# A change to a kernel

A Trainium2 kernel in raw Bass. Each change is traced through the code before it is run; then its result is given, and at the end why.

## The inputs

The reference program's inputs, by name, type and shape:

~~~text
x: float32 [32, 64, 1024]
itok_B_78_3631: int32 [32]
itok_B_0_23: int32 [32]
L0_cond_log_dt: float32 [64]
L0_cond_C: float32 [64, 64, 2]
L0_cond_log_A_real: float32 [64, 64]
L0_cond_A_imag: float32 [64, 64]
L0_cond_D: float32 [64]
L1_cond_W: float32 [1024, 1024]
L1_cond_b: float32 [1024]
L1_cond_lora_As: float32 [32, 1024, 16]
L1_cond_lora_Bs: float32 [32, 16, 1024]
~~~

## The kernel

This version passes the check below. Parts that the changes do not touch are left out, as marked.

~~~python
from contextlib import ExitStack
import concourse.bass as bass
from concourse import mybir
ALU = mybir.AluOpType
ACT = mybir.ActivationFunctionType
AX_X = mybir.AxisListType.X
F32 = mybir.dt.float32
F32R = mybir.dt.float32r
I32 = mybir.dt.int32
P = 128
B, H, L = 32, 64, 1024
N = 64
Q = 128
ND = L // Q
G = 8
NG = H // G
R = 16
SLOTS = 32
NT = B // 2
# ... lines 20 to 25 stand in the diff
    0, 129, 257, 385, 449, 450, 451, 459, 483, 611, 613)
def constants():
# ... lines 28 to 30 left out
    c[:, C_J:C_J + NJ] = np.arange(NJ)
# ... lines 32 to 43 left out
def conv_then_lora(nc, xT, par, dvec, lens, slots, wT, bias2, loraA, loraB, consts, out):
    kpad = nc.dram_tensor("kpad", [2, G, 2 * Q], F32, kind="Internal").ap()
    with ExitStack() as ctx:
        def sb(name, shape, dt=F32, stack=ctx):
            return stack.enter_context(nc.sbuf_tensor(name, shape, dt))
        def sem(name):
            return ctx.enter_context(nc.semaphore(name))
        x = sb("x", [P, H, ND * B])
        w_hi = sb("w_hi", [P, ND, L], F32R)
        w_lo = sb("w_lo", [P, ND, L], F32R)
        cst = sb("cst", [P, C_END])
        slot_ids = sb("slot_ids", [1, B], I32)
# ... lines 56 to 62 stand in the diff
        exps = [sb(f"exps{u}", [P, G, NJ], stack=one) for u in range(2)]
        exps_rev = sb("exps_rev", [P, G, Q], stack=one)
        vin = sb("vin", [P, G, P], stack=one)
        rot = sb("rot", [P, G, 2, N], stack=one)
        hank = sb("hank", [P, G, Q], stack=one)
        toep = [sb(f"toep{u}", [P, G, Q], stack=one) for u in range(2)]
        st = [sb(f"st{u}", [P, G, ND - 1, B], stack=one) for u in range(2)]
        sa = sb("sa", [P, G, B], stack=one)
        sx = sb("sx", [P, G, B], stack=one)
        ym = [sb(f"ym{u}", [P, 2, ND * B], stack=one) for u in range(2)]
        prm = exps[1][:].rearrange("p g j -> p (g j)")[:, 0:5 * H].rearrange("p (k h) -> p k h", k=5)
        freq = sb("freq", [P, H + G], stack=one)
        lam_own = sb("lam_own", [P, H], stack=one)
        lam_cross = sb("lam_cross", [P, H], stack=one)
        coef = sb("coef", [P, H, 2], stack=one)
        mask = sb("mask", [P, ND, B], stack=one)
        len_sb = sb("len_sb", [P, B], I32, stack=one)
        d_sb = sb("d_sb", [G, NG], stack=one)
        kcol = sb("kcol", [P, G], stack=one)
        krow = sb("krow", [G, Q], stack=one)
        zero = hank[0:2 * G, 0, :]
        one.close()
        two = ExitStack()
        a_raw = [sb(f"a_raw{u}", [P, 2, P], stack=two) for u in range(2)]
        b_raw = [sb(f"b_raw{u}", [2 * R, L], stack=two) for u in range(2)]
        a_hi = [sb(f"a_hi{u}", [P, ND, 2 * R], F32R, stack=two) for u in range(2)]
        a_lo = [sb(f"a_lo{u}", [P, ND, 2 * R], F32R, stack=two) for u in range(2)]
        xs_hi = [sb(f"xs_hi{u}", [P, ND, P], F32R, stack=two) for u in range(2)]
        xs_lo = [sb(f"xs_lo{u}", [P, ND, P], F32R, stack=two) for u in range(2)]
        KB = 3 * 32 + 2
        b_stk = [sb(f"b_stk{u}", [KB, L], F32R, stack=two) for u in range(2)]
        h_stk = [sb(f"h_stk{u}", [KB, P], F32R, stack=two) for u in range(2)]
        h_f32 = sb("h_f32", [2 * R, P], stack=two)
        bias = sb("bias", [KB, L], stack=two)
        bias_t = sb("bias_t", [KB, L], stack=two)
        res = [sb(f"res{u}", [P, L], stack=two) for u in range(2)]
        two.close()
# ... lines 100 to 105 stand in the diff
        zeros_made = sem("zeros_made")
        zeros_stored = sem("zeros_stored")
        k_stored = sem("k_stored")
        hankel_in = sem("hankel_in")
# ... lines 110 to 115 stand in the diff
        turn_ready = sem("turn_ready")
        whole_ready = sem("whole_ready")
        frac_ready = sem("frac_ready")
        sin_ready = sem("sin_ready")
        modes_ready = sem("modes_ready")
        mag_ready = sem("mag_ready")
        coef_ready = sem("coef_ready")
        rot_ready = sem("rot_ready")
        exps_ready = sem("exps_ready")
        rev_ready = sem("rev_ready")
        v_made = sem("v_made")
        v_ready = sem("v_ready")
        u_ready = sem("u_ready")
        kcol_ready = sem("kcol_ready")
# ... lines 130 to 135 stand in the diff
        w_eye = sem("w_eye")
        w_hi_ready = sem("w_hi_ready")
        w_lo_ready = sem("w_lo_ready")
        in_a = [sem(f"in_a{u}") for u in range(2)]
        in_b = [sem(f"in_b{u}") for u in range(2)]
        in_bias = sem("in_bias")
# ... lines 142 to 147 left out
        h_ready = sem("h_ready")
        h_step = sem("h_step")
# ... lines 150 to 156 stand in the diff
        block = ctx.enter_context(nc.Block())
        @block.sync
        def _(sp):
            def load_x(g, u):
                sp.dma_start(x[:, bass.ds(g * G, G), :], xT[:, bass.ds(g * G, G), :]).then_inc(in_x[u], 16)
            def load_w(g):
                sp.dma_start(w_raw[:], wT[:, bass.ds(g, 1), :].rearrange("p c o -> p (c o)")).then_inc(in_w, 16)
            def hankel(q, u, first=False):
                sp.wait_ge(krow_ready, q * 2 + 2)
                sp.dma_start(kpad[u, :, Q:2 * Q], krow[:]).then_inc(k_stored, 16)
                sp.wait_ge(k_stored, q * 16 + 16)
                if not first:
# ... lines 169 to 184 stand in the diff
                if more_x:
                    sp.wait_ge(in_x[u], i * 16 + 16)
                    load_x(g + 2, u)
                hankel(g + 1, 1 - u)
                sp.wait_ge(w_lo_ready, g + 1)
                load_w(g + 1)
            with sp.Fori(0, 3) as i:
# ... lines 192 to 194 left out
            def load_ab(t, u):
                for k in range(2):
                    s = sp.value_load(slot_ids[0:1, bass.ds(t * 2 + k, 1)], min_val=0, max_val=SLOTS - 1)
                    sp.dma_start(a_raw[u][:, k, :],
                                 A_DRAM[bass.ds(s, 1)].rearrange("s p f -> (s p) f")).then_inc(in_a[u], 16)
                    sp.dma_start(b_raw[u][R * k:R * k + R, :],
                                 B_DRAM[bass.ds(s, 1)].rearrange("s r f -> (s r) f")).then_inc(in_b[u], 16)
            sp.wait_ge(exps_ready, 2 * NG)
            load_ab(0, 0)
            load_ab(1, 1)
            sp.wait_ge(added, 2 + NG * YQ)
            sp.dma_start(bias[3 * 32:KB, :], bias2).then_inc(in_bias, 16)
            def tile(t, u, last=False):
                if not last:
                    sp.wait_ge(a_lo_ready, t + 1)
                    sp.wait_ge(b_ready, t + 1)
                    load_ab(t + 2, u)
                sp.wait_ge(out_taken, t * 2 + 4 + 2)
                sp.dma_start(out[bass.ds(t * P, P), :], res[u][:]).then_inc(out_stored[u], 16)
            with sp.Fori(0, NT // 2 - 1) as i:
                for u in range(2):
                    tile(i * 2 + u, u)
            for u in range(2):
                tile(NT - 2 + u, u, last=True)
            for u in range(2):
                sp.wait_ge(out_stored[u], 16 * (NT // 2 + 1))
# ... lines 221 to 263 stand in the diff
            def outputs(g, u):
                pe.wait_ge(toep_ready, g * 2 + 2)
                pe.wait_ge(scan_step, g * STEPS + STEPS)
                for r in range(YQ):
                    pe.wait_ge(masked, g * YQ + r + 1)
                    for k in range(2):
                        c = 2 * r + k
                        pe.matmul(psY[:, r % 2, k * 256:(k + 1) * 256], toep[u][:, c, :],
                                  x[:, bass.ds(g * G + c, 1), :].rearrange("p a f -> p (a f)"),
                                  start=True, stop=False)
# ... lines 274 to 294 stand in the diff
                hp = psY[0:2 * R, u, 0:P]
                pe.wait_ge(xs_lo_ready, t + 1)
                pe.wait_ge(a_lo_ready, t + 1)
                n = 0
                for c in range(ND):
                    for a, v in ((a_hi, xs_hi), (a_lo, xs_hi), (a_hi, xs_lo)):
                        mm = pe.matmul(hp, a[u][:, c, :], v[u][:, c, :],
                                       start=(n == 0), stop=(n == 3 * ND - 1))
                        n += 1
                mm.then_inc(h_ready, 1)
                pe.wait_ge(w_lo_ready, NG)
                pe.wait_ge(out_taken, t * 2 + 2)
                for half in range(2):
# ... lines 308 to 315 left out
                    pe.matmul(acc[:, cols], h_stk[u][:, :], b_stk[u][:, cols],
                              start=False, stop=True).then_inc(out_ready, 1)
            with pe.Fori(0, NT // 2) as i:
                for u in range(2):
                    tile(i * 2 + u, u)
# ... lines 321 to 328 stand in the diff
                a.then_inc(turn_ready, 1)
# ... lines 330 to 398 stand in the diff
                act.activation(xs_hi[u][:].rearrange("p d (b h) -> p d b h", b=2),
                               x[:].rearrange("p h (d b) -> p d b h", b=B)[:, :, bass.ds(t * 2, 2), :],
                               ACT.Copy).then_inc(xs_hi_ready, 1)
            def split_a(t, u, i):
                act.wait_ge(in_a[u], i * 32 + 32)
                act.activation(a_hi[u][:].rearrange("p c (k r) -> p c k r", k=2),
                               a_raw[u][:].rearrange("p k (c r) -> p c k r", r=R), ACT.Copy).then_inc(a_hi_ready, 1)
            def take(t, u, i):
                for half in range(2):
                    act.wait_ge(out_ready, t * 2 + 4 + half + 1)
                    if half == 0:
                        act.wait_ge(out_stored[u], i * 16 + 16)
                    act.activation(res[u][:, 512 * half:512 * half + 512],
                                   psU[:, 4 * u + 2 * half:4 * u + 2 * half + 2, :].rearrange("p a f -> p (a f)"),
                                   ACT.Copy).then_inc(out_taken, 1)
            act.wait_ge(added, 2 + NG * YQ)
            split_x(0, 0)
            split_a(0, 0, 0)
            with act.Fori(0, NT // 2 - 1) as i:
                for u in range(2):
                    t = i * 2 + u
# ... lines 420 to 425 left out
            take(NT - 1, 1, NT // 2 - 1)
        @block.vector
# ... lines 428 to 599 stand in the diff
                for k in range(2):
                    ins = dve.tensor_tensor(xs_lo[u][:, :, k * H:(k + 1) * H],
                                            src[:, :, bass.ds(t * 2 + k, 1), :].rearrange("p d b h -> p d (b h)"),
                                            xs_hi[u][:, :, k * H:(k + 1) * H].bitcast(F32), ALU.subtract)
                ins.then_inc(xs_lo_ready, 1)
            def low_a(t, u):
                dve.wait_ge(a_hi_ready, t + 1)
                dve.tensor_tensor(a_lo[u][:].rearrange("p c (k r) -> p c k r", k=2),
                                  a_raw[u][:].rearrange("p k (c r) -> p c k r", r=R),
                                  a_hi[u][:].bitcast(F32).rearrange("p c (k r) -> p c k r", k=2),
                                  ALU.subtract).then_inc(a_lo_ready, 1)
            def stack_b(t, u, i):
                dve.wait_ge(in_b[u], i * 32 + 32)
                dve.wait_ge(out_ready, t * 2 + 2)
                dve.tensor_copy(b_stk[u][0:32, :], b_raw[u][:]).then_inc(b_hi_ready, 1)
                dve.tensor_copy(b_stk[u][32:64, :], b_raw[u][:]).then_inc(b_hi_ready, 1)
                dve.wait_ge(b_hi_ready, t * 2 + 2)
                dve.tensor_tensor(b_stk[u][64:96, :], b_raw[u][:], b_stk[u][0:32, :].bitcast(F32),
                                  ALU.subtract).then_inc(b_ready, 1)
            def stack_h(t, u):
                dve.wait_ge(h_ready, t + 1)
                hp = psY[0:2 * R, u, 0:P]
                own = cst[0:2 * R, C_BM:C_BM + P]
                dve.tensor_tensor(h_f32[:], hp, own, ALU.mult).then_inc(h_step, 1)
                dve.tensor_tensor(h_stk[u][0:32, :], hp, own, ALU.mult).then_inc(h_step, 1)
                dve.tensor_tensor(h_stk[u][64:96, :], hp, own, ALU.mult).then_inc(h_step, 1)
                dve.wait_ge(h_step, t * 4 + 3)
                dve.tensor_tensor(h_stk[u][32:64, :], h_f32[:], h_stk[u][0:32, :].bitcast(F32),
# ... lines 628 to 633 stand in the diff
                    t = i * 2 + u
                    stack_h(t, u)
                    low_x(t + 1, 1 - u)
# ... lines 637 to 644 left out
        def _(pool):
            def fraction(q):
                pool.wait_ge(whole_ready, q + 1)
                pool.tensor_tensor(phase[:], turn[:], phase[:], ALU.subtract).then_inc(frac_ready, 1)
            def magnitude(q):
                if not (isinstance(q, int) and q == 0):
                    pool.wait_ge(exps_ready, q * 2)
# ... lines 652 to 658 stand in the diff
            def rotation(q):
                if not (isinstance(q, int) and q == 0):
                    pool.wait_ge(v_made, q * 2)
                else:
                    pool.wait_ge(coef_ready, 4)
                pool.tensor_tensor(rot[:].rearrange("p c a n -> p (c a) n"),
                                   cst[:, C_M2:C_M2 + N].unsqueeze(1).to_broadcast([P, 2 * G, N]),
                                   coef[:, bass.ds(q * G, G), :].rearrange("p c a -> p (c a)").unsqueeze(2)
                                   .to_broadcast([P, 2 * G, N]), ALU.mult).then_inc(rot_ready, 1)
            def eye_w(g):
                pool.wait_ge(in_w, g * 16 + 16)
                d = w_raw[:, bass.ds(g * Q, Q)]
                pool.tensor_tensor(d, d, cst[:, C_EYE:C_EYE + P], ALU.add).then_inc(w_eye, 1)
            def low_w(g):
                pool.wait_ge(w_hi_ready, g + 1)
                pool.tensor_tensor(w_lo[:, bass.ds(g, 1), :].rearrange("p c o -> p (c o)"), w_raw[:],
                                   w_hi[:, bass.ds(g, 1), :].rearrange("p c o -> p (c o)").bitcast(F32),
                                   ALU.subtract).then_inc(w_lo_ready, 1)
            def add_y(g, r):
                pool.wait_ge(masked, g * YQ + r + 3)
                d = x[:, bass.ds(g * G + 2 * r, 2), :]
                pool.tensor_tensor(d, d, ym[r % 2][:], ALU.add).then_inc(added, 1)
            def weights_and_sums(g):
                eye_w(g)
                add_y(g, 0)
                add_y(g, 1)
                low_w(g)
                add_y(g, 2)
                add_y(g, 3)
            pool.memset(credit[0:1, 0:1], 0.0).then_inc(added, 2)
            pool.memset(credit[0:1, 1:2], 0.0).then_inc(out_ready, 4)
# ... lines 690 to 696 stand in the diff
                rotation(q)
            with pool.Fori(0, 3) as i:
                for u in range(2):
                    g = i * 2 + u
                    fraction(g + 2)
                    magnitude(g + 2)
# ... lines 703 to 709 stand in the diff
    from concourse.bass_utils import run_bass_kernel_spmd
    a = {k: np.asarray(v) for k, v in inputs.items()}
    both = lambda m: np.concatenate([m, m], axis=0)
    ld = np.broadcast_to(a["L0_cond_log_dt"][None, :], (P, H))
    c = a["L0_cond_C"]
    arrays = {
        "xT": np.ascontiguousarray(a["x"].reshape(B, H, ND, Q).transpose(3, 1, 2, 0).reshape(Q, H, ND * B)),
# ... lines 717 to 730 left out
    args = [nc.dram_tensor(n, v.shape, mybir.dt.from_np(v.dtype), kind="ExternalInput").ap()
# ... lines 732 to 736 left out
~~~

## The check

Each version is built for the chip and then run in the instruction-level simulator with its race detector on. The run must end, and the outputs must be finite and agree with the reference within bounds. A version can fail by a data race, a semaphore race, a deadlock, NaN or inf, wrong values, a read of memory that it has not written, or a refusal by the build. The simulator fills memory that was never written with NaN and refuses most reads of bytes that still belong to an earlier tile.

## Change 1, to the kernel above

~~~diff
--- before.py
+++ after.py
@@ -20,6 +20,9 @@
 PI = 3.141592653589793
 TWO_PI = 6.2831850
 ROUND = 12582912.0
+LOG2E = 1.4426950408889634
+LN2_HI = 0.693359375
+LN2_LO = -2.12194440e-4
 NJ = Q + 1
 MA, MB = 8, 16
 C_J, C_EYE, C_REV, C_M2, C_OFF, C_OFFX, C_LPOS, C_EXP, C_BM, C_SEL, C_END = (
@@ -56,7 +59,7 @@
         credit = sb("credit", [1, 8])
         one = ExitStack()
         modes = sb("modes", [P, H, MB + MA], stack=one)
-        mag = sb("mag", [P, G, Q], stack=one)
+        mag = sb("mag", [P, G, NJ], stack=one)
         turn = sb("turn", [P, G, NJ], stack=one)
         phase = sb("phase", [P, G, NJ], stack=one)
         w_raw = sb("w_raw", [P, L], stack=one)
@@ -100,6 +103,7 @@
         psU = ctx.enter_context(nc.psum_tensor("psU", [P, G, 256], F32))
         psY = ctx.enter_context(nc.psum_tensor("psY", [P, 2, 512], F32))
         psV = ctx.enter_context(nc.psum_tensor("psV", [P, 2, 512], F32))
+        in_par = sem("in_par")
         in_small = sem("in_small")
         in_x = [sem(f"in_x{u}") for u in range(2)]
         in_w = sem("in_w")
@@ -110,6 +114,7 @@
         flipped = sem("flipped")
         toep_ready = sem("toep_ready")
         dve_step = sem("dve_step")
+        rates_ready = sem("rates_ready")
         act_param = sem("act_param")
         freq_ready = sem("freq_ready")
         lam_args = sem("lam_args")
@@ -130,6 +135,9 @@
         k_turned = sem("k_turned")
         krow_ready = sem("krow_ready")
         scan_step = sem("scan_step")
+        u_copied = sem("u_copied")
+        pool_step = sem("pool_step")
+        two_c = sem("two_c")
         y_ready = sem("y_ready")
         masked = sem("masked")
         added = sem("added")
@@ -150,7 +158,7 @@
         out_ready = sem("out_ready")
         out_taken = sem("out_taken")
         out_stored = [sem(f"out_stored{u}") for u in range(2)]
-        STEPS = 1 + 5 * (ND - 2)
+        STEPS = 5 * (ND - 2)
         YQ = G // 2
         A_DRAM = loraA
         B_DRAM = loraB
@@ -169,16 +177,15 @@
                     sp.wait_ge(flipped, q * 2)
                 src = bass.AP(tensor=kpad.tensor, offset=u * G * 2 * Q + 1, ap=[[1, P], [2 * Q, G], [1, Q]])
                 sp.dma_start(hank[:], src).then_inc(hankel_in, 16)
-            sp.dma_start(prm, par).then_inc(in_small, 16)
-            sp.dma_start(cst[:], consts).then_inc(in_small, 16)
+            sp.dma_start(prm, par).then_inc(in_par, 16)
             sp.dma_start(len_sb[:], lens).then_inc(in_small, 16)
             sp.dma_start(d_sb[:], dvec).then_inc(in_small, 16)
             sp.dma_start(slot_ids[:], slots).then_inc(in_small, 16)
             load_x(0, 0)
             sp.wait_ge(zeros_made, 1)
             sp.dma_start(kpad[:, :, 0:Q].rearrange("u c q -> (u c) q"), zero).then_inc(zeros_stored, 16)
+            load_x(1, 1)
             load_w(0)
-            load_x(1, 1)
             sp.wait_ge(zeros_stored, 16)
             hankel(0, 0, first=True)
             def group(g, u, i, more_x=True):
@@ -221,43 +228,43 @@
         @block.tensor
         def _(pe):
             def make_v(q):
-                early = isinstance(q, int) and q < 2
                 pe.wait_ge(rot_ready, q + 1)
-                pe.wait_ge(rev_ready, q + 1)
                 for half in range(2):
-                    if not early:
-                        pe.wait_ge(toep_ready, q * 2 - 4 + half + 1)
+                    pe.wait_ge(rev_ready, q * 2 + half + 1)
+                    if not isinstance(q, int):
+                        pe.wait_ge(toep_ready, q * 2 - 2 + half + 1)
                     elif q == 1:
                         pe.wait_ge(v_ready, half + 1)
-                    if half == 0 and not (early and q == 0):
-                        pe.wait_ge(krow_ready, q * 2)
+                        if half == 0:
+                            pe.wait_ge(krow_ready, 2)
                     for k in range(4):
                         c = 4 * half + k
                         mm = pe.matmul(psV[:, half, k * P:(k + 1) * P], exps_rev[:, c, :],
                                        rot[:, c, :, :].rearrange("p a n -> p (a n)"), start=True, stop=True)
                     mm.then_inc(v_made, 1)
-            def inject(q, u, i, first=False):
-                pe.wait_ge(v_ready, q * 2 + 2)
+            def inject(q, u, i):
                 pe.wait_ge(in_x[u], i * 16 + 16)
-                if not first:
-                    pe.wait_ge(scan_step, q * STEPS)
-                for c in range(G):
-                    mm = pe.matmul(psU[:, c, 0:(ND - 1) * B], vin[:, c, :],
-                                   x[:, bass.ds(q * G + c, 1), 0:(ND - 1) * B].rearrange("p a f -> p (a f)"),
-                                   start=True, stop=True)
-                mm.then_inc(u_ready, 1)
+                for half in range(2):
+                    pe.wait_ge(v_ready, q * 2 + half + 1)
+                    if not (isinstance(q, int) and q == 0):
+                        pe.wait_ge(u_copied, q * 2 - 2 + half + 1)
+                    for k in range(4):
+                        c = 4 * half + k
+                        mm = pe.matmul(psU[:, c, 0:(ND - 1) * B], vin[:, c, :],
+                                       x[:, bass.ds(q * G + c, 1), 0:(ND - 1) * B].rearrange("p a f -> p (a f)"),
+                                       start=True, stop=True)
+                    mm.then_inc(u_ready, 1)
+            def turn_k(q):
                 pe.wait_ge(kcol_ready, q + 1)
-                if not first:
-                    pe.wait_ge(toep_ready, q * 2 - 1)
+                if isinstance(q, int) and q == 1:
+                    pe.wait_ge(toep_ready, 1)
                 pe.matmul(psV[0:G, 0, 0:Q], kcol[:], cst[:, C_REV:C_REV + Q],
                           start=True, stop=True).then_inc(k_turned, 1)
-            def flip(q, last=False):
+            def flip(q):
                 pe.wait_ge(hankel_in, q * 16 + 16)
                 for half in range(2):
-                    if not last:
-                        pe.wait_ge(v_ready, q * 2 + 2 + half + 1)
-                    if last and half == 0:
-                        pe.wait_ge(krow_ready, 2 * NG)
+                    if isinstance(q, int) and q == 0:
+                        pe.wait_ge(v_ready, 2 + half + 1)
                     pe.matmul(psV[:, half, :], cst[:, C_REV:C_REV + Q],
                               hank[:, 4 * half:4 * half + 4, :].rearrange("p c j -> p (c j)"),
                               start=True, stop=True).then_inc(flipped, 1)
@@ -274,21 +281,24 @@
                         mm = pe.matmul(psY[:, r % 2, k * 256 + B:(k + 1) * 256], exps[u][:, c, 1:NJ],
                                        st[u][:, c, :, :].rearrange("p d b -> p (d b)"), start=False, stop=True)
                     mm.then_inc(y_ready, 1)
-            pe.wait_ge(in_small, 80)
+            pe.wait_ge(in_small, 64)
             make_v(0)
-            inject(0, 0, 0, first=True)
+            inject(0, 0, 0)
+            turn_k(0)
             make_v(1)
+            inject(1, 1, 0)
             flip(0)
+            turn_k(1)
             with pe.Fori(0, 3) as i:
                 for u in range(2):
                     g = i * 2 + u
-                    inject(g + 1, 1 - u, i + u)
                     outputs(g, u)
+                    flip(g + 1)
                     make_v(g + 2)
-                    flip(g + 1)
-            inject(7, 1, 3)
+                    inject(g + 2, u, i + 1)
+                    turn_k(g + 2)
             outputs(6, 0)
-            flip(7, last=True)
+            flip(7)
             outputs(7, 1)
             def tile(t, u):
                 acc = psU[:, 4 * u:4 * u + 4, :].rearrange("p a f -> p (a f)")
@@ -321,8 +331,7 @@
         @block.scalar
         def _(act):
             def turns(q):
-                if not (isinstance(q, int) and q == 0):
-                    act.wait_ge(frac_ready, q)
+                act.wait_ge(frac_ready, q)
                 for c in range(G):
                     a = act.activation(turn[:, c, :], cst[:, C_J:C_J + NJ], ACT.Identity,
                                        bias=cst[:, C_OFF:C_OFF + 1], scale=freq[:, bass.ds(q * G + c, 1)])
@@ -330,69 +339,85 @@
             def sines(q):
                 act.wait_ge(frac_ready, q + 1)
                 act.activation(phase[:], phase[:], ACT.Sin, scale=TWO_PI).then_inc(sin_ready, 1)
-            def reverse(q):
-                act.wait_ge(exps_ready, q * 2 + 2)
+            def reverse(q, u, half):
+                act.wait_ge(exps_ready, q * 2 + half + 1)
                 if not (isinstance(q, int) and q == 0):
-                    act.wait_ge(v_made, q * 2)
-                act.activation(exps_rev[:], exps_of(q)[:, :, Q - 1::-1], ACT.Copy).then_inc(rev_ready, 1)
-            def exps_of(q):
-                return exps[par_of[0]]
-            par_of = [0]
+                    act.wait_ge(v_made, q * 2 - 2 + half + 1)
+                rows = slice(4 * half, 4 * half + 4)
+                act.activation(exps_rev[:, rows, :], exps[u][:, rows, Q - 1::-1], ACT.Copy).then_inc(rev_ready, 1)
             def copy_v(q):
                 for half in range(2):
                     act.wait_ge(v_made, q * 2 + half + 1)
-                    if half == 0 and not (isinstance(q, int) and q == 0):
-                        act.wait_ge(u_ready, q)
+                    if not (isinstance(q, int) and q == 0):
+                        act.wait_ge(u_ready, q * 2 - 2 + half + 1)
                         act.wait_ge(kcol_ready, q)
                     act.activation(vin[:, 4 * half:4 * half + 4, :].rearrange("p c s -> p (c s)"),
                                    psV[:, half, :], ACT.Copy).then_inc(v_ready, 1)
-            def copy_toep(q, u):
+            def copy_u(q, u):
                 for half in range(2):
-                    act.wait_ge(flipped, q * 2 + half + 1)
-                    if half == 0 and not (isinstance(q, int) and q < 2):
-                        act.wait_ge(masked, q * YQ - YQ + 2)
-                    act.activation(toep[u][:, 4 * half:4 * half + 4, :].rearrange("p c j -> p (c j)"),
-                                   psV[:, half, :], ACT.Copy).then_inc(toep_ready, 1)
+                    act.wait_ge(u_ready, q * 2 + half + 1)
+                    if half == 0 and not isinstance(q, int):
+                        act.wait_ge(y_ready, q * YQ - YQ)
+                    rows = slice(4 * half, 4 * half + 4)
+                    act.activation(st[u][:, rows, :, :].rearrange("p c d b -> p c (d b)"),
+                                   psU[:, rows, 0:(ND - 1) * B], ACT.Copy).then_inc(u_copied, 1)
+            def k_rows(q):
+                act.wait_ge(k_turned, q + 1)
+                if not (isinstance(q, int) and q == 0):
+                    act.wait_ge(k_stored, q * 16)
+                act.activation(krow[:, 1:Q], psV[0:G, 0, 1:Q], ACT.Copy).then_inc(krow_ready, 1)
+                act.activation(krow[:, 0:1], psV[0:G, 0, 0:1], ACT.Identity,
+                               bias=d_sb[:, bass.ds(q, 1)]).then_inc(krow_ready, 1)
+            def copy_toep(q, u, half):
+                act.wait_ge(flipped, q * 2 + half + 1)
+                if half == 0 and not (isinstance(q, int) and q < 2):
+                    act.wait_ge(masked, q * YQ - YQ + 2)
+                act.activation(toep[u][:, 4 * half:4 * half + 4, :].rearrange("p c j -> p (c j)"),
+                               psV[:, half, :], ACT.Copy).then_inc(toep_ready, 1)
             def split_w(g):
                 act.wait_ge(w_eye, g + 1)
                 act.activation(w_hi[:, bass.ds(g, 1), :].rearrange("p c o -> p (c o)"), w_raw[:],
                                ACT.Copy).then_inc(w_hi_ready, 1)
+            act.dma_start(cst[:], consts).then_inc(in_small, 16)
             tmp = st[1][:].rearrange("p g d b -> p (g d b)")
-            act.wait_ge(in_small, 80)
-            act.activation(tmp[:, 0:H], prm[:, 0, :], ACT.Exp).then_inc(act_param, 1)
-            act.activation(tmp[:, H:2 * H], prm[:, 1, :], ACT.Exp).then_inc(act_param, 1)
-            act.wait_ge(lam_args, 1)
+            act.wait_ge(rates_ready, 2)
             act.activation(tmp[:, 4 * H:5 * H], tmp[:, 2 * H:3 * H], ACT.Tanh, scale=0.5).then_inc(act_param, 1)
             act.activation(tmp[:, 5 * H:6 * H], tmp[:, 2 * H:3 * H], ACT.Exp, scale=float(Q)).then_inc(act_param, 1)
-            act.wait_ge(freq_ready, 1)
-            turns(0)
+            act.wait_ge(lam_args, 1)
+            act.activation(modes[:], modes[:], ACT.Exp).then_inc(modes_ready, 1)
             act.wait_ge(lam_args, 2)
-            act.activation(modes[:], modes[:], ACT.Exp).then_inc(modes_ready, 1)
+            act.activation(tmp[:, 8 * H:12 * H], tmp[:, 8 * H:12 * H], ACT.Sin, scale=TWO_PI).then_inc(act_param, 1)
             sines(0)
-            act.wait_ge(lam_args, 3)
-            act.activation(tmp[:, 8 * H:12 * H], tmp[:, 8 * H:12 * H], ACT.Sin, scale=TWO_PI).then_inc(act_param, 1)
             turns(1)
-            par_of[0] = 0
-            reverse(0)
+            for half in range(2):
+                reverse(0, 0, half)
             copy_v(0)
             sines(1)
+            copy_u(0, 0)
+            k_rows(0)
+            for half in range(2):
+                reverse(1, 1, half)
+            copy_v(1)
             turns(2)
-            par_of[0] = 1
-            reverse(1)
-            copy_v(1)
-            copy_toep(0, 0)
+            copy_u(1, 1)
+            for half in range(2):
+                copy_toep(0, 0, half)
             with act.Fori(0, 3) as i:
                 for u in range(2):
                     g = i * 2 + u
+                    k_rows(g + 1)
                     sines(g + 2)
                     turns(g + 3)
                     split_w(g)
-                    par_of[0] = u
-                    reverse(g + 2)
+                    for half in range(2):
+                        copy_toep(g + 1, 1 - u, half)
+                        reverse(g + 2, u, half)
                     copy_v(g + 2)
-                    copy_toep(g + 1, 1 - u)
-            copy_toep(7, 1)
+                    copy_u(g + 2, u)
+            k_rows(7)
             split_w(6)
+            for half in range(2):
+                copy_toep(7, 1, half)
             split_w(7)
             def split_x(t, u):
                 act.wait_ge(out_ready, t * 2 + 2)
@@ -428,172 +453,153 @@
         def _(dve):
             count = [0]
             def step(ins):
+                mark(ins)
+                dve.wait_ge(dve_step, count[0])
+            def mark(ins):
                 count[0] += 1
                 ins.then_inc(dve_step, 1)
-                dve.wait_ge(dve_step, count[0])
             tmp = st[1][:].rearrange("p g d b -> p (g d b)")
             def col(k, n=1):
                 return tmp[:, k * H:(k + n) * H]
-            dt, ea, decay, theta, tanh, eq = (col(k) for k in range(6))
-            are, t0, args = col(6), col(7), col(8, 4)
-            cr, ci, aim = prm[:, 3, :], prm[:, 4, :], prm[:, 2, :]
             def whole(q):
                 dve.wait_ge(turn_ready, q + 1)
                 dve.tensor_scalar(phase[:], turn[:], ROUND, -ROUND, ALU.add, ALU.add).then_inc(whole_ready, 1)
-            def powers(q, u, first=False):
+            def powers(q, u, half):
                 dve.wait_ge(sin_ready, q + 1)
-                dve.wait_ge(mag_ready, q + 1)
-                if not first:
+                dve.wait_ge(mag_ready, q + 2)
+                if not isinstance(q, int):
                     dve.wait_ge(y_ready, q * YQ - YQ)
-                dve.tensor_tensor(exps[u][:, :, 1:NJ], phase[:, :, 1:NJ], mag[:], ALU.mult).then_inc(exps_ready, 1)
-                dve.tensor_copy(exps[u][:, :, 0:1], phase[:, :, 0:1]).then_inc(exps_ready, 1)
-            def sum_k(q, first=False):
+                rows = slice(4 * half, 4 * half + 4)
+                dve.tensor_tensor(exps[u][:, rows, :], phase[:, rows, :], mag[:, rows, :],
+                                  ALU.mult).then_inc(exps_ready, 1)
+            def sum_k(q):
                 dve.wait_ge(v_ready, q * 2 + 2)
-                if not first:
+                if not (isinstance(q, int) and q == 0):
                     dve.wait_ge(k_turned, q)
                 dve.tensor_reduce(kcol[:], vin[:, :, 0:N], AX_X, ALU.add).then_inc(kcol_ready, 1)
-            def k_rows(q, first=False):
-                dve.wait_ge(k_turned, q + 1)
-                if not first:
-                    dve.wait_ge(k_stored, q * 16)
-                dve.tensor_copy(krow[:, 1:Q], psV[0:G, 0, 1:Q]).then_inc(krow_ready, 1)
-                dve.tensor_tensor(krow[:, 0:1], psV[0:G, 0, 0:1], d_sb[:, bass.ds(q, 1)],
-                                  ALU.add).then_inc(krow_ready, 1)
             def mask_y(g, r):
                 dve.wait_ge(y_ready, g * YQ + r + 1)
                 dve.wait_ge(added, g * YQ + r + 1)
                 m = mask[:].rearrange("p d b -> p (d b)").unsqueeze(1).to_broadcast([P, 2, ND * B])
                 dve.tensor_tensor(ym[r % 2][:], psY[:, r % 2, :].rearrange("p (a f) -> p a f", a=2), m,
                                   ALU.mult).then_inc(masked, 1)
-            def scan(q, u, between):
+            def scan(q, u, fillers):
                 base = q * STEPS
-                dve.wait_ge(u_ready, q + 1)
+                fillers = list(fillers)
+                def fill():
+                    if fillers:
+                        f, *args = fillers.pop(0)
+                        f(*args)
                 s = st[u]
                 own = lam_own[:, bass.ds(q * G, G)].unsqueeze(2).to_broadcast([P, G, B])
                 cross = lam_cross[:, bass.ds(q * G, G)].unsqueeze(2).to_broadcast([P, G, B])
-                dve.tensor_copy(s[:, :, 0, :], psU[:, :, 0:B]).then_inc(scan_step, 1)
-                between(0)
+                dve.wait_ge(u_copied, q * 2 + 2)
                 for d in range(1, ND - 1):
-                    done = base + (1 + 5 * (d - 1))
-                    dve.wait_ge(scan_step, done)
+                    done = base + 5 * (d - 1)
+                    if d > 1:
+                        fill()
+                        dve.wait_ge(scan_step, done)
                     dve.tensor_tensor(sa[:], s[:, :, d - 1, :], own, ALU.mult).then_inc(scan_step, 1)
                     dve.tensor_tensor(sx[0:N], s[N:P, :, d - 1, :], cross[N:P], ALU.mult).then_inc(scan_step, 1)
                     dve.tensor_tensor(sx[N:P], s[0:N, :, d - 1, :], cross[0:N], ALU.mult).then_inc(scan_step, 1)
                     dve.wait_ge(scan_step, done + 1)
-                    dve.tensor_tensor(sa[:], sa[:], psU[:, :, d * B:(d + 1) * B], ALU.add).then_inc(scan_step, 1)
+                    dve.tensor_tensor(s[:, :, d, :], s[:, :, d, :], sa[:], ALU.add).then_inc(scan_step, 1)
+                    fill()
                     dve.wait_ge(scan_step, done + 4)
-                    dve.tensor_tensor(s[:, :, d, :], sa[:], sx[:], ALU.add).then_inc(scan_step, 1)
-                    between(d)
+                    dve.tensor_tensor(s[:, :, d, :], s[:, :, d, :], sx[:], ALU.add).then_inc(scan_step, 1)
+                while fillers:
+                    fill()
+            dt, ea, decay, theta, tanh, eq = (col(k) for k in range(6))
+            are, args = col(6), col(8, 4)
+            cr, ci, aim = prm[:, 3, :], prm[:, 4, :], prm[:, 2, :]
             dve.memset(zero, 0.0).then_inc(zeros_made, 1)
-            dve.wait_ge(in_small, 80)
-            dve.wait_ge(act_param, 2)
-            dve.tensor_tensor(theta, aim, dt, ALU.mult).then_inc(dve_step, 1)
-            count[0] += 1
-            step(dve.tensor_scalar(are, ea, -1.0, None, ALU.mult))
-            dve.tensor_tensor(decay, are, dt, ALU.mult).then_inc(lam_args, 1)
+            dve.memset(mag[:, :, 0:1], 1.0).then_inc(mag_ready, 1)
             step(dve.memset(freq[:, H:H + G], 0.0))
+            logs = prm[:, 0:2, :].rearrange("p k h -> p (k h)")
+            k2, r2, q2_, p2 = col(12, 2), col(14, 2), col(16, 2), col(18, 2)
+            dve.wait_ge(in_par, 16)
+            step(dve.tensor_scalar(k2, logs, LOG2E, ROUND, ALU.mult, ALU.add))
+            step(dve.tensor_scalar(k2, k2, -ROUND, -126.0, ALU.add, ALU.max))
+            step(dve.scalar_tensor_tensor(r2, k2, -LN2_HI, logs, ALU.mult, ALU.add))
+            step(dve.scalar_tensor_tensor(r2, k2, -LN2_LO, r2, ALU.mult, ALU.add))
+            mark(dve.tensor_scalar(p2.bitcast(I32), k2, 127.0, 8388608.0, ALU.add, ALU.mult))
+            step(dve.tensor_scalar(q2_, r2, 1.0 / 5040, 1.0 / 720, ALU.mult, ALU.add))
+            step(dve.tensor_tensor(q2_, q2_, r2, ALU.mult))
+            for c in (1.0 / 120, 1.0 / 24, 1.0 / 6, 0.5, 1.0):
+                step(dve.scalar_tensor_tensor(q2_, q2_, c, r2, ALU.add, ALU.mult))
+            step(dve.scalar_tensor_tensor(col(0, 2), q2_, 1.0, p2, ALU.add, ALU.mult))
+            dve.tensor_tensor(theta, aim, dt, ALU.mult).then_inc(rates_ready, 1)
+            dve.scalar_tensor_tensor(decay, ea, -1.0, dt, ALU.mult, ALU.mult).then_inc(rates_ready, 1)
+            dve.wait_ge(rates_ready, 2)
             dve.tensor_scalar(freq[:, 0:H], theta, 1.0 / (2 * PI), None, ALU.mult).then_inc(freq_ready, 1)
-            dve.wait_ge(lam_args, 1)
+            dve.tensor_scalar(are, ea, -1.0, None, ALU.mult).then_inc(freq_ready, 1)
+            dve.wait_ge(in_small, 64)
             jm = cst[:, C_EXP:C_EXP + MA + MB].unsqueeze(1).to_broadcast([P, H, MA + MB])
             dve.tensor_tensor(modes[:], decay.unsqueeze(2).to_broadcast([P, H, MA + MB]), jm,
                               ALU.mult).then_inc(lam_args, 1)
-            whole(0)
-            dve.wait_ge(freq_ready, 1)
+            dve.wait_ge(freq_ready, 2)
             f = freq[:, 0:H]
-            dve.tensor_scalar(args[:, 0:H], f, float(Q), 0.25, ALU.mult, ALU.add).then_inc(dve_step, 1)
-            dve.tensor_scalar(args[:, H:2 * H], f, float(Q), cst[:, C_OFFX:C_OFFX + 1], ALU.mult,
-                              ALU.add).then_inc(dve_step, 1)
-            count[0] += 2
+            mark(dve.tensor_scalar(args[:, 0:H], f, float(Q), 0.25, ALU.mult, ALU.add))
+            mark(dve.tensor_scalar(args[:, H:2 * H], f, float(Q), cst[:, C_OFFX:C_OFFX + 1], ALU.mult, ALU.add))
             step(dve.tensor_copy(args[:, 2 * H:3 * H], f))
             wh = col(12, 3)
             step(dve.tensor_scalar(wh, args[:, 0:3 * H], ROUND, -ROUND, ALU.add, ALU.add))
             step(dve.tensor_tensor(args[:, 0:3 * H], args[:, 0:3 * H], wh, ALU.subtract))
             dve.tensor_scalar(args[:, 3 * H:4 * H], args[:, 2 * H:3 * H], 0.5, None, ALU.mult).then_inc(lam_args, 1)
-            om, em1, den, q1, q2 = (col(k) for k in range(15, 20))
-            dve.wait_ge(act_param, 4)
+            whole(0)
+            om, em1 = col(15), col(16)
+            dve.wait_ge(act_param, 1)
             step(dve.tensor_scalar(om, tanh, -1.0, 1.0, ALU.mult, ALU.add))
             step(dve.reciprocal(om, om))
             step(dve.scalar_tensor_tensor(em1, tanh, 2.0, om, ALU.mult, ALU.mult))
-            step(dve.tensor_tensor(q1, are, are, ALU.mult))
-            step(dve.tensor_tensor(q2, aim, aim, ALU.mult))
-            step(dve.tensor_tensor(den, q1, q2, ALU.add))
+            den, wr, wi = col(22), col(24), col(26)
+            dve.wait_ge(two_c, 3)
             step(dve.reciprocal(den, den))
+            mark(dve.scalar_tensor_tensor(wr, wr, 2.0, den, ALU.mult, ALU.mult))
+            mark(dve.scalar_tensor_tensor(wi, wi, 2.0, den, ALU.mult, ALU.mult))
             s_own, s_cross, s_th, s_half = (args[:, k * H:(k + 1) * H] for k in range(4))
-            sq, cosm, nr, ni = (col(k) for k in range(20, 24))
-            dve.wait_ge(act_param, 5)
-            step(dve.tensor_tensor(sq, s_half, s_half, ALU.mult))
+            sq, cosm, nr, ni, m1, m2, m3, m4 = (col(k) for k in (20, 21, 12, 13, 14, 15, 17, 18))
+            dve.wait_ge(act_param, 3)
+            mark(dve.tensor_tensor(sq, s_half, s_half, ALU.mult))
+            step(dve.scalar_tensor_tensor(ni, em1, 1.0, s_th, ALU.add, ALU.mult))
             step(dve.tensor_scalar(cosm, sq, -2.0, 1.0, ALU.mult, ALU.add))
-            step(dve.tensor_tensor(q1, em1, cosm, ALU.mult))
-            step(dve.scalar_tensor_tensor(nr, sq, -2.0, q1, ALU.mult, ALU.add))
-            step(dve.scalar_tensor_tensor(ni, em1, 1.0, s_th, ALU.add, ALU.mult))
-            step(dve.tensor_tensor(q1, nr, are, ALU.mult))
-            step(dve.tensor_tensor(q2, ni, aim, ALU.mult))
-            step(dve.tensor_tensor(q1, q1, q2, ALU.add))
-            step(dve.tensor_tensor(q2, ni, are, ALU.mult))
-            step(dve.tensor_tensor(sq, nr, aim, ALU.mult))
-            step(dve.tensor_tensor(q2, q2, sq, ALU.subtract))
-            step(dve.scalar_tensor_tensor(q1, q1, 2.0, den, ALU.mult, ALU.mult))
-            step(dve.scalar_tensor_tensor(q2, q2, 2.0, den, ALU.mult, ALU.mult))
-            step(dve.tensor_tensor(nr, cr, q1, ALU.mult))
-            step(dve.tensor_tensor(ni, ci, q2, ALU.mult))
-            step(dve.tensor_tensor(nr, nr, ni, ALU.subtract))
-            step(dve.tensor_tensor(ni, cr, q2, ALU.mult))
-            step(dve.tensor_tensor(sq, ci, q1, ALU.mult))
-            step(dve.tensor_tensor(ni, ni, sq, ALU.add))
-            dve.tensor_copy(coef[0:N, :, 0], nr[0:N, :]).then_inc(coef_ready, 1)
-            dve.tensor_copy(coef[0:N, :, 1], ni[0:N, :]).then_inc(coef_ready, 1)
-            dve.tensor_copy(coef[N:P, :, 0], ni[N:P, :]).then_inc(coef_ready, 1)
-            dve.tensor_scalar(coef[N:P, :, 1], nr[N:P, :], -1.0, None, ALU.mult).then_inc(coef_ready, 1)
-            powers(0, 0, first=True)
-            step(dve.tensor_tensor(lam_own[:], s_own, eq, ALU.mult))
+            step(dve.tensor_tensor(cosm, em1, cosm, ALU.mult))
+            step(dve.scalar_tensor_tensor(nr, sq, -2.0, cosm, ALU.mult, ALU.add))
+            mark(dve.tensor_tensor(m1, nr, wr, ALU.mult))
+            mark(dve.tensor_tensor(m2, ni, wi, ALU.mult))
+            mark(dve.tensor_tensor(m3, nr, wi, ALU.mult))
+            mark(dve.tensor_tensor(m4, ni, wr, ALU.mult))
+            mark(dve.tensor_tensor(lam_own[:], s_own, eq, ALU.mult))
             step(dve.tensor_tensor(lam_cross[:], s_cross, eq, ALU.mult))
+            dve.tensor_tensor(coef[0:N, :, 0], m1[0:N, :], m2[0:N, :], ALU.subtract).then_inc(coef_ready, 1)
+            dve.tensor_tensor(coef[0:N, :, 1], m3[0:N, :], m4[0:N, :], ALU.add).then_inc(coef_ready, 1)
+            dve.tensor_tensor(coef[N:P, :, 0], m3[N:P, :], m4[N:P, :], ALU.add).then_inc(coef_ready, 1)
+            dve.tensor_tensor(coef[N:P, :, 1], m2[N:P, :], m1[N:P, :], ALU.subtract).then_inc(coef_ready, 1)
+            powers(0, 0, 0)
+            powers(0, 0, 1)
             dve.tensor_tensor(mask[:], cst[:, C_LPOS:C_LPOS + ND].unsqueeze(2).to_broadcast([P, ND, B]),
                               len_sb[:].unsqueeze(1).to_broadcast([P, ND, B]), ALU.is_lt).then_inc(masked, 2)
             dve.wait_ge(masked, 2)
             whole(1)
-            sum_k(0, first=True)
-            def between_first(d):
-                if d == 0:
-                    k_rows(0, first=True)
-                if d == 4:
-                    powers(1, 1, first=True)
-            scan(0, 0, between_first)
+            sum_k(0)
+            powers(1, 1, 0)
+            powers(1, 1, 1)
             whole(2)
+            scan(0, 0, [])
+            sum_k(1)
             with dve.Fori(0, 3) as i:
                 for u in range(2):
                     g = i * 2 + u
-                    sum_k(g + 1)
-                    def between(d):
-                        if d == 0:
-                            k_rows(g + 1)
-                        if 1 <= d <= YQ:
-                            mask_y(g, d - 1)
-                        if d == YQ:
-                            powers(g + 2, u)
-                    scan(g + 1, 1 - u, between)
-                    whole(g + 3)
-            sum_k(7)
-            def between_last(d):
-                if d == 0:
-                    k_rows(7)
-                if 1 <= d <= YQ:
-                    mask_y(6, d - 1)
-            scan(7, 1, between_last)
+                    scan(g + 1, 1 - u, [(mask_y, g, r) for r in range(YQ)]
+                         + [(powers, g + 2, u, 0), (powers, g + 2, u, 1), (whole, g + 3)])
+                    sum_k(g + 2)
+            scan(7, 1, [(mask_y, 6, r) for r in range(YQ)])
             for r in range(YQ):
                 mask_y(7, r)
+                dve.wait_ge(masked, 2 + 7 * YQ + r + 1)
+                d = x[:, 7 * G + 2 * r:7 * G + 2 * r + 2, :]
+                dve.tensor_tensor(d, d, ym[r % 2][:], ALU.add).then_inc(added, 1)
             dve.wait_ge(added, 2 + NG * YQ)
-            for u in range(2):
-                dve.memset(h_stk[u][3 * 32:KB, :].bitcast(F32), 1.0).then_inc(dve_step, 1)
-                count[0] += 1
-            dve.wait_ge(in_bias, 16)
-            rows = slice(3 * 32, KB)
-            hi = b_stk[0][rows, :]
-            step(dve.tensor_copy(hi, bias[rows, :]))
-            step(dve.tensor_tensor(bias_t[rows, :], bias[rows, :], hi.bitcast(F32), ALU.subtract))
-            step(dve.tensor_scalar(bias[rows, :], hi.bitcast(F32), cst[rows, C_SEL:C_SEL + 1], None, ALU.mult))
-            for u in range(2):
-                step(dve.scalar_tensor_tensor(b_stk[u][rows, :], bias_t[rows, :], cst[rows, C_SEL + 1:C_SEL + 2],
-                                              bias[rows, :], ALU.mult, ALU.add))
             def low_x(t, u):
                 dve.wait_ge(xs_hi_ready, t + 1)
                 src = x[:].rearrange("p h (d b) -> p d b h", b=B)
@@ -628,6 +634,17 @@
                                   ALU.subtract).then_inc(h_step, 1)
             low_x(0, 0)
             low_a(0, 0)
+            for u in range(2):
+                mark(dve.memset(h_stk[u][3 * 32:KB, :].bitcast(F32), 1.0))
+            dve.wait_ge(in_bias, 16)
+            rows = slice(3 * 32, KB)
+            hi = b_stk[0][rows, :]
+            step(dve.tensor_copy(hi, bias[rows, :]))
+            step(dve.tensor_tensor(bias_t[rows, :], bias[rows, :], hi.bitcast(F32), ALU.subtract))
+            step(dve.tensor_scalar(bias[rows, :], hi.bitcast(F32), cst[rows, C_SEL:C_SEL + 1], None, ALU.mult))
+            for u in range(2):
+                step(dve.scalar_tensor_tensor(b_stk[u][rows, :], bias_t[rows, :], cst[rows, C_SEL + 1:C_SEL + 2],
+                                              bias[rows, :], ALU.mult, ALU.add))
             stack_b(0, 0, 0)
             with dve.Fori(0, NT // 2 - 1) as i:
                 for u in range(2):
@@ -652,7 +669,7 @@
                 else:
                     pool.wait_ge(modes_ready, 1)
                 t = modes[:, bass.ds(q * G, G), :]
-                pool.tensor_tensor(mag[:].rearrange("p c (m n) -> p c m n", m=MA),
+                pool.tensor_tensor(mag[:, :, 1:NJ].rearrange("p c (m n) -> p c m n", m=MA),
                                    t[:, :, MB:MB + MA].unsqueeze(3).to_broadcast([P, G, MA, MB]),
                                    t[:, :, 0:MB].unsqueeze(2).to_broadcast([P, G, MA, MB]),
                                    ALU.mult).then_inc(mag_ready, 1)
@@ -690,7 +707,23 @@
             pool.memset(credit[0:1, 2:3], 0.0).then_inc(out_taken, 4)
             pool.memset(credit[0:1, 3:4], 0.0).then_inc(out_stored[0], 16)
             pool.memset(credit[0:1, 4:5], 0.0).then_inc(out_stored[1], 16)
-            pool.wait_ge(in_small, 80)
+            tmp = st[1][:].rearrange("p g d b -> p (g d b)")
+            pool.wait_ge(in_small, 64)
+            pool.wait_ge(freq_ready, 2)
+            for c in range(G):
+                ins = pool.tensor_scalar(turn[:, c, :], cst[:, C_J:C_J + NJ], freq[:, c:c + 1],
+                                         cst[:, C_OFF:C_OFF + 1], ALU.mult, ALU.add)
+            ins.then_inc(turn_ready, 1)
+            def col(k):
+                return tmp[:, k * H:(k + 1) * H]
+            are, aim, cr, ci = col(6), prm[:, 2, :], prm[:, 3, :], prm[:, 4, :]
+            for n, (o, a, b) in enumerate(((22, are, are), (23, aim, aim), (24, cr, are), (25, ci, aim),
+                                           (26, ci, are), (27, cr, aim))):
+                pool.tensor_tensor(col(o), a, b, ALU.mult).then_inc(pool_step, 1)
+            pool.wait_ge(pool_step, 6)
+            pool.tensor_tensor(col(22), col(22), col(23), ALU.add).then_inc(two_c, 1)
+            pool.tensor_tensor(col(24), col(24), col(25), ALU.add).then_inc(two_c, 1)
+            pool.tensor_tensor(col(26), col(26), col(27), ALU.subtract).then_inc(two_c, 1)
             for q in range(2):
                 fraction(q)
                 magnitude(q)
@@ -703,7 +736,8 @@
                     rotation(g + 2)
                     weights_and_sums(g)
             weights_and_sums(6)
-            weights_and_sums(7)
+            eye_w(7)
+            low_w(7)
 def kernel(**inputs):
     import numpy as np
     import concourse.bacc as bacc
~~~

### Trace

1. The diff in order.
- Constants `LOG2E`, `LN2_HI`, `LN2_LO`; `mag` grows to NJ=129 columns.
- New semaphores `in_par`, `rates_ready`, `u_copied`, `pool_step`, `two_c`; STEPS becomes 30.
- sync: `par` moves to `in_par`, `consts` moves to the scalar queue, and `load_x(1, 1)` goes before `load_w(0)`.
- tensor: `make_v`, `inject` go by halves; `turn_k` is split off; loop order changes (psU, psV).
- scalar: `reverse` by halves, new `copy_u` (psU to `st`), `k_rows` moved here, `turns(0)` gone.
- vector: polynomial exp, new coefficients, `scan` in place on `st`, fillers, bias block moved, and a tail that adds group 7 into `x` and increments `added`.
- gpsimd: `mag` at columns 1:NJ, `turns(0)`, products in `tmp`, `weights_and_sums(7)` cut to `eye_w(7)`, `low_w(7)`.

2. Loads. `in_small` has four increments: `cst`, `len_sb`, `d_sb`, `slot_ids`, giving 64, the number waited for. `prm` is read on DVE after `in_par` 16. Pool reads it after `freq_ready` 2, which follows that wait. Closed.

3. Exponential. k2 is the rounded log·LOG2E, r2 the remainder, and the Horner chain 1/5040, 1/720, 1/120, 1/24, 1/6, 0.5, 1 followed by `(q+1)*p2` gives e^r·2^k. `p2` is (k+127)·2^23 written as int32; the product has at most eight significant bits, so it is exact in fp32. It is only marked, but the next `step` waits for a count that includes it. `col(0,2)` is dt, ea.

4. Is `tmp` large enough, and are its columns clear of each other? `st[1]` holds 8·7·32=1792 floats, or 28 columns of 64; the highest used is 27. m2 takes column 15 after `om` was used; m3 and m4 take 17 and 18 after q2_ and p2 died. wr = cr·are+ci·aim and wi = ci·are−cr·aim; nr·wr−ni·wi and nr·wi+ni·wr equal the old products expanded. DVE waits `two_c` 3 before reading columns 22, 24 and 26.

5. Does `copy_u(1, 1)` overwrite `tmp` too early? It needs `u_ready` 3, hence `v_made` 3, hence `rot_ready` 2, hence `coef_ready` 4, which follows the last reads of m1 to m4 and of `eq`. `exps[1]`, which aliases `prm`, is written by `powers(1, 1, ...)` after `two_c` 3, so Pool's products have finished.

6. `mag`: the memset gives `mag_ready` 1, `magnitude(q)` adds one each, and `powers` waits q+2. Column 0 stays 1.0, so `exps` column 0 equals `phase` column 0 as before. `magnitude(1)` waits `exps_ready` 2, both halves of q=0.

7. psV. `turn_k(0)` waits `kcol_ready` 1, which follows `v_ready` 2. `make_v(1)` waits `v_ready` 1, 2 and `krow_ready` 2. `flip(0)` waits `v_ready` 3, 4; `turn_k(1)` waits `toep_ready` 1. First loop trip: `outputs(0, 0)` waits `toep_ready` 2, `flip(1)` waits `hankel_in` 32 (after krow 4), `make_v(2)` waits `toep_ready` 3, 4, `turn_k(2)` waits `kcol_ready` 3 (after `v_ready` 6). Both banks are evacuated before each write.

8. psU and `st`. A half of psU is four 1 KiB rows, two banks, so ACT's copy of one half and PE's write of the other share none. `inject(q)` half h waits `u_copied` 2q−1+h, the copy of the previous group's half. `copy_u(2, 0)` waits `y_ready` 4: group 0 complete. Last trip, q=7: `y_ready` 24, groups 0 to 5, the last user of `st[1]` being 5. Closed.

9. `scan`: six values of d with five increments each make 30, matching STEPS. At d=1 no wait precedes the first multiply. `sa`'s last reader was covered by an earlier `done + 4` wait; `sx`'s last reader is one earlier instruction of the same DVE queue. The skill page on PSUM calls VectorE's queue strict FIFO; this is write-after-read, not the read-after-write that the Vector page warns about. It is a small residual risk. `whole(g + 3)` falls at d=4, after a wait on an instruction issued behind `powers(g + 2, u, 1)`.

10. Start-up order for a cycle. Pool's turns give `turn_ready` 1, then `whole(0)`, `fraction(0)`, `sines(0)`, `turns(1)`, `powers(0)`, `whole(1)`, `fraction(1)`, `sines(1)`. `turns(2)` follows `copy_v(1)`, whose `make_v(1)` needs `krow_ready` 2 from `k_rows(0)`, which precedes it on ACT. No cycle appears.

11. The tail. `added` had only Pool increments: the memset's 2, then `add_y`. Now for r in 0..3 DVE runs `mask_y(7, r)`, waits `masked`, and runs `dve.tensor_tensor(d, d, ym[r % 2][:], ALU.add).then_inc(added, 1)`. Pool's total after `weights_and_sums(6)` is 2+28=30; increment 29 is `add_y(6, 2)` and 30 is `add_y(6, 3)`.
- r=0: `dve.wait_ge(added, g * YQ + r + 1)` asks for 29. Only Pool has incremented so far, so `add_y(6, 2)`, last reader of `ym[0]`, is done.
- DVE then adds its own one.
- r=1: the wait asks for 30. It is meant to prove that `add_y(6, 3)` finished reading `ym[1]`. With Pool at 29 and DVE's increment it is already 30.

12. Does another wait order `add_y(6, 3)` before DVE's increment or before `mask_y(7, 1)`? `add_y(6, 3)` waits `masked` 30, given by `mask_y(6, 3)`. `mask_y(7, 1)` also waits `y_ready` 30; PE's `outputs(7, 1)` for r=1 waits `masked` 30, again DVE's own and not Pool's completion. The `masked` 31 wait is also DVE's own. No edge comes from Pool: `low_w(7)` and `eye_w(7)` follow `add_y(6, 3)`, but their increments are not waited on here. So Pool's 30th increment and DVE's first are unordered, and either can satisfy the wait.

13. Consequence: DVE may write `ym[1]` while Pool's `add_y(6, 3)` reads it. Whether the accesses overlap in time depends on the schedule; that two engines' increments can meet the wait for 30 holds on every one. r=2 and r=3 inherit the mixed count, while the final wait for 34 needs all of them and is sound.

14. Forecast: the remaining new accesses close, with d=1 of `scan` the weakest. The fault met first is the semaphore `added`, incremented by Pool and DVE without order around the wait for 30; a data race on `ym[1]` is its possible companion.

Verdict before the run: it fails with a semaphore race (chance of passing: 9 in 100).

### Result

The version failed with a data race.

~~~text
RaceCondition: Single-core race (core 0)
WRITE(sx) without proper synchronization with prior op READ(sx) which is DVE instruction #87, but this WRITE is only synchronized with DVE instructions through #86.
Prior Instruction I-1663 : DVE TensorTensor wait:S[scan_step]>=29 out=[dt.float32@st0_set+192:[[1792, 128], [224, 8], [1, 32]]] in=[dt.float32@st0_set+192:[[1792, 128], [224, 8], [1, 32]], dt.float32@sx_set:[[256, 128], [1, 256]]] op=AluOpType.add  update:S[scan_step]++1
Current Instruction I-1688 : DVE TensorTensor out=[dt.float32@sx_set:[[256, 64], [1, 256]]] in=[dt.float32@st1_set+114688:[[1792, 64], [224, 8], [1, 32]], dt.float32@lam_cross_set:R[DVE_tmp_1693][[64, 64], [1, 8], [0, 32]]] op=AluOpType.mult  update:S[scan_step]++1
~~~

## Trying a fix

Step 9 met this unguarded reuse: I-1663 is d=6 of `scan(0)`, reading `sx` as DVE #87; I-1688 opens `scan(1)`'s `sx` writes, ordered through #86. Restore d=1's `scan_step` wait. Steps 11-13's `added` race, and `low_w(7)` no longer preceding `added` 34, are mended too.

~~~diff
--- before.py
+++ after.py
@@ -499,5 +499,5 @@
                     if d > 1:
                         fill()
-                        dve.wait_ge(scan_step, done)
+                    dve.wait_ge(scan_step, done)
                     dve.tensor_tensor(sa[:], s[:, :, d - 1, :], own, ALU.mult).then_inc(scan_step, 1)
                     dve.tensor_tensor(sx[0:N], s[N:P, :, d - 1, :], cross[N:P], ALU.mult).then_inc(scan_step, 1)
@@ -595,4 +595,6 @@
                     sum_k(g + 2)
             scan(7, 1, [(mask_y, 6, r) for r in range(YQ)])
+            dve.wait_ge(added, 2 + 7 * YQ)
+            dve.wait_ge(w_lo_ready, NG)
             for r in range(YQ):
                 mask_y(7, r)
~~~

At d=1 the wait asks for `q * STEPS`, thus the previous scan's last `sx` read. Waiting `added` 30 puts Pool's increments before DVE's. Waiting `w_lo_ready` 8 puts `low_w(7)`'s read of `w_raw` before `added` 34, after which `xs_lo[0]` and `xs_hi[1]` reuse those bytes. Neither producer needs the DVE tail, so no cycle appears. The first run stopped early; a hidden fault in the loops or left-out lines is the main risk. Chance of passing: 77 in 100.

The patched version passed the check.

The pass confirms that the patched order satisfies the check; the version was not run on a chip. The unconditional `scan_step` wait cures the `sx` fault. The two tail waits were not tested alone, so no run shows either to be needed; the case for them rests on the printed code. They give up overlap of `mask_y(7, 0)` with `add_y(6, 3)` and `low_w(7)`; the `w_lo_ready` wait could stand before the last DVE add instead.

## Why change 1 failed

The deciding rule is the message's: a write to a buffer must be synchronized with an earlier read of it, on the same engine too. Before the change, the wait at d=1 asked for the increment of the scan's opening `tensor_copy`. That copy was issued behind the previous scan's last read of `sx`, so its completion covered the reader. The change removed both the copy and that wait.

Harm on a chip is unclear: the Trainium skill's PSUM page calls the VectorE queue strict FIFO, and its VectorE page measured a same-engine read-after-write stale with no op between. Here it is a write after a read, with `sum_k(1)` and the `sa` multiply between.

The trace in hindsight. Step 9 stood on the spot: "At d=1 no wait precedes the first multiply." It then excused `sx` by the strict FIFO queue, which is issue order and not a wait, and left "a small residual risk". Strictly, the `u_copied` wait does precede that multiply, but it does not cover the `sx` reader. The kernel's own waits for `done + 1` and `done + 4`, and the dropped d=1 wait, showed same-engine order being built by semaphores.

Step 14 and the verdict named the `added` race as the fault met first, which was false. The count in step 11 is right: Pool at 29 plus DVE's one meets the wait for 30. But the run stopped at `sx`, so that fault was never reported. The patched version lacks it, because DVE waits for Pool's 30 before its own first increment.

Step 14's "the remaining new accesses close" was false for `sx`. Step 13 also called the final wait for 34 sound, which holds for the count alone. Pool's last adds used to follow `low_w(7)`, so 34 also implied that `w_raw` had been read; with those adds moved to DVE it no longer did, and the trace did not ask what else that wait had ordered.

To carry over. When a change to a software-synchronized loop drops a wait, check each scratch buffer separately: before the first compute write that reuses it, some wait or an explicit drain must cover its last compute or DMA reader, on the same engine too. Covering the reader of `sa` did not cover the reader of `sx`.
